# Start-up staging of the one-hot tables and the first-layer weights: new scratch homes, reload order and first-step schedule

A Trainium2 kernel in raw Bass, reviewed for correctness before it was run.

## The reference

~~~python
import numpy as np
import jax
import jax.numpy as jnp
def _softmax(x, axis=-1):
    return jax.nn.softmax(x, axis=axis)
def _gelu(x):
    return jax.nn.gelu(x, approximate=True)
def _silu(x):
    return jax.nn.silu(x)
def _sigmoid(x):
    return jax.nn.sigmoid(x)
def _layernorm(x, axis=-1, eps=1e-05):
    m = jnp.mean(x, axis=axis, keepdims=True)
    v = jnp.var(x, axis=axis, keepdims=True)
    return (x - m) / jnp.sqrt(v + eps)
def _scatter_add(tgt, idx, src, axis=0):
    return tgt.at[idx].add(src)
def _segment_sum(src, seg, n):
    return jax.ops.segment_sum(src, seg, n)
kernel_name = 'mk_dlrm_tower_d1_rec_r8_64daf3'
def setup_inputs(seed: int=0):
    np.random.seed(seed)
    _w = jnp.asarray
    def _rec_inputs():
        import jax
        import jax.numpy as jnp
        _tk = jax.random.key(seed)
        ids = jnp.stack([jax.random.randint(jax.random.fold_in(_tk, 200 + f), (2048,), 0, v, jnp.int32) for f, v in enumerate([12500, 1250, 125000, 1000, 12500, 1000, 1000, 1000, 1000, 1250, 1250, 1000, 12500, 12500, 1250, 1000, 12500, 12500, 1000, 1250, 1000, 12500, 1250, 12500, 1250, 1250])], axis=1)
        tbl_0 = 0.05 * jax.random.normal(jax.random.fold_in(_tk, 500 + 0), (12500, 128), jnp.float32)
        tbl_1 = 0.05 * jax.random.normal(jax.random.fold_in(_tk, 500 + 1), (1250, 128), jnp.float32)
        tbl_2 = 0.05 * jax.random.normal(jax.random.fold_in(_tk, 500 + 2), (125000, 128), jnp.float32)
        tbl_3 = 0.05 * jax.random.normal(jax.random.fold_in(_tk, 500 + 3), (1000, 128), jnp.float32)
        tbl_4 = 0.05 * jax.random.normal(jax.random.fold_in(_tk, 500 + 4), (12500, 128), jnp.float32)
        tbl_5 = 0.05 * jax.random.normal(jax.random.fold_in(_tk, 500 + 5), (1000, 128), jnp.float32)
        tbl_6 = 0.05 * jax.random.normal(jax.random.fold_in(_tk, 500 + 6), (1000, 128), jnp.float32)
        tbl_7 = 0.05 * jax.random.normal(jax.random.fold_in(_tk, 500 + 7), (1000, 128), jnp.float32)
        tbl_8 = 0.05 * jax.random.normal(jax.random.fold_in(_tk, 500 + 8), (1000, 128), jnp.float32)
        tbl_9 = 0.05 * jax.random.normal(jax.random.fold_in(_tk, 500 + 9), (1250, 128), jnp.float32)
        tbl_10 = 0.05 * jax.random.normal(jax.random.fold_in(_tk, 500 + 10), (1250, 128), jnp.float32)
        tbl_11 = 0.05 * jax.random.normal(jax.random.fold_in(_tk, 500 + 11), (1000, 128), jnp.float32)
        tbl_12 = 0.05 * jax.random.normal(jax.random.fold_in(_tk, 500 + 12), (12500, 128), jnp.float32)
        tbl_13 = 0.05 * jax.random.normal(jax.random.fold_in(_tk, 500 + 13), (12500, 128), jnp.float32)
        tbl_14 = 0.05 * jax.random.normal(jax.random.fold_in(_tk, 500 + 14), (1250, 128), jnp.float32)
        tbl_15 = 0.05 * jax.random.normal(jax.random.fold_in(_tk, 500 + 15), (1000, 128), jnp.float32)
        tbl_16 = 0.05 * jax.random.normal(jax.random.fold_in(_tk, 500 + 16), (12500, 128), jnp.float32)
        tbl_17 = 0.05 * jax.random.normal(jax.random.fold_in(_tk, 500 + 17), (12500, 128), jnp.float32)
        tbl_18 = 0.05 * jax.random.normal(jax.random.fold_in(_tk, 500 + 18), (1000, 128), jnp.float32)
        tbl_19 = 0.05 * jax.random.normal(jax.random.fold_in(_tk, 500 + 19), (1250, 128), jnp.float32)
        tbl_20 = 0.05 * jax.random.normal(jax.random.fold_in(_tk, 500 + 20), (1000, 128), jnp.float32)
        tbl_21 = 0.05 * jax.random.normal(jax.random.fold_in(_tk, 500 + 21), (12500, 128), jnp.float32)
        tbl_22 = 0.05 * jax.random.normal(jax.random.fold_in(_tk, 500 + 22), (1250, 128), jnp.float32)
        tbl_23 = 0.05 * jax.random.normal(jax.random.fold_in(_tk, 500 + 23), (12500, 128), jnp.float32)
        tbl_24 = 0.05 * jax.random.normal(jax.random.fold_in(_tk, 500 + 24), (1250, 128), jnp.float32)
        tbl_25 = 0.05 * jax.random.normal(jax.random.fold_in(_tk, 500 + 25), (1250, 128), jnp.float32)
        _rk = jax.random.fold_in(_tk, 7)
        r_dense_output = -0.000520686 + 1.00062 * jax.random.normal(jax.random.fold_in(_rk, 101), (2048, 128), jnp.float32)
        W_top1 = 0.0405887 * jax.random.normal(jax.random.fold_in(_tk, 801), (607, 512), jnp.float32)
        W_top2 = 0.0441942 * jax.random.normal(jax.random.fold_in(_tk, 802), (512, 256), jnp.float32)
        W_top3 = 0.0625 * jax.random.normal(jax.random.fold_in(_tk, 803), (256, 1), jnp.float32)
        b_top1 = jnp.zeros((512,), jnp.float32)
        b_top2 = jnp.zeros((256,), jnp.float32)
        return (r_dense_output, ids, tbl_0, tbl_1, tbl_2, tbl_3, tbl_4, tbl_5, tbl_6, tbl_7, tbl_8, tbl_9, tbl_10, tbl_11, tbl_12, tbl_13, tbl_14, tbl_15, tbl_16, tbl_17, tbl_18, tbl_19, tbl_20, tbl_21, tbl_22, tbl_23, tbl_24, tbl_25, W_top1, b_top1, W_top2, b_top2, W_top3)
    r_dense_output, ids, tbl_0, tbl_1, tbl_2, tbl_3, tbl_4, tbl_5, tbl_6, tbl_7, tbl_8, tbl_9, tbl_10, tbl_11, tbl_12, tbl_13, tbl_14, tbl_15, tbl_16, tbl_17, tbl_18, tbl_19, tbl_20, tbl_21, tbl_22, tbl_23, tbl_24, tbl_25, W_top1, b_top1, W_top2, b_top2, W_top3 = _rec_inputs()
    def _L0_rec_setup():
        import jax, jax.numpy as jnp
        import numpy as np
        B, NUM_SPARSE, D = (2048, 26, 128)
        key = jax.random.key(seed)
        k1, k2 = jax.random.split(key)
        dense_output = jax.random.normal(k1, (B, D), dtype=jnp.float32)
        embeddings = jax.random.normal(k2, (B, NUM_SPARSE, D), dtype=jnp.float32)
        return {'dense_output': dense_output, 'embeddings': embeddings}
    _L0_rec_all = _L0_rec_setup()
    _L0_rec_in = {k: v for k, v in _L0_rec_all.items() if k in ()}
    del _L0_rec_all
    return {'r_dense_output': r_dense_output, 'ids': ids, 'tbl_0': tbl_0, 'tbl_1': tbl_1, 'tbl_2': tbl_2, 'tbl_3': tbl_3, 'tbl_4': tbl_4, 'tbl_5': tbl_5, 'tbl_6': tbl_6, 'tbl_7': tbl_7, 'tbl_8': tbl_8, 'tbl_9': tbl_9, 'tbl_10': tbl_10, 'tbl_11': tbl_11, 'tbl_12': tbl_12, 'tbl_13': tbl_13, 'tbl_14': tbl_14, 'tbl_15': tbl_15, 'tbl_16': tbl_16, 'tbl_17': tbl_17, 'tbl_18': tbl_18, 'tbl_19': tbl_19, 'tbl_20': tbl_20, 'tbl_21': tbl_21, 'tbl_22': tbl_22, 'tbl_23': tbl_23, 'tbl_24': tbl_24, 'tbl_25': tbl_25, 'W_top1': W_top1, 'b_top1': b_top1, 'W_top2': W_top2, 'b_top2': b_top2, 'W_top3': W_top3}
def reference(r_dense_output, ids, tbl_0, tbl_1, tbl_2, tbl_3, tbl_4, tbl_5, tbl_6, tbl_7, tbl_8, tbl_9, tbl_10, tbl_11, tbl_12, tbl_13, tbl_14, tbl_15, tbl_16, tbl_17, tbl_18, tbl_19, tbl_20, tbl_21, tbl_22, tbl_23, tbl_24, tbl_25, W_top1, b_top1, W_top2, b_top2, W_top3):
    import jax
    import jax.numpy as jnp
    def _L0_rec_ref(dense_output, embeddings):
        import jax, jax.numpy as jnp
        import numpy as np
        B, NUM_SPARSE, D = (2048, 26, 128)
        combined = jnp.concatenate([dense_output[:, None, :], embeddings], axis=1)
        interactions = jnp.einsum('bfd,bgd->bfg', combined, combined)
        F = combined.shape[1]
        iu, ju = jnp.triu_indices(F, k=1)
        interactions_flat = interactions[:, iu, ju]
        return jnp.concatenate([dense_output, interactions_flat], axis=1)
    e = jnp.stack([tbl_0[ids[:, 0]], tbl_1[ids[:, 1]], tbl_2[ids[:, 2]], tbl_3[ids[:, 3]], tbl_4[ids[:, 4]], tbl_5[ids[:, 5]], tbl_6[ids[:, 6]], tbl_7[ids[:, 7]], tbl_8[ids[:, 8]], tbl_9[ids[:, 9]], tbl_10[ids[:, 10]], tbl_11[ids[:, 11]], tbl_12[ids[:, 12]], tbl_13[ids[:, 13]], tbl_14[ids[:, 14]], tbl_15[ids[:, 15]], tbl_16[ids[:, 16]], tbl_17[ids[:, 17]], tbl_18[ids[:, 18]], tbl_19[ids[:, 19]], tbl_20[ids[:, 20]], tbl_21[ids[:, 21]], tbl_22[ids[:, 22]], tbl_23[ids[:, 23]], tbl_24[ids[:, 24]], tbl_25[ids[:, 25]]], axis=1)
    z = _L0_rec_ref(r_dense_output, e)
    z = z.reshape(z.shape[0], -1)
    h = jnp.concatenate([z, r_dense_output], axis=1)
    h = jnp.maximum(h @ W_top1 + b_top1, 0.0)
    h = jnp.maximum(h @ W_top2 + b_top2, 0.0)
    y = h @ W_top3
    return y
_drawn_inputs = setup_inputs
def setup_inputs(seed=0):
    import zlib
    import numpy as np
    out = dict(_drawn_inputs(seed))
    spreads = {'b_top1': (0.0, 0.1), 'b_top2': (0.0, 0.1)}
    factors = {}
    for name, (base, spread) in spreads.items():
        noise = np.random.default_rng([zlib.crc32(name.encode()), seed]).standard_normal(out[name].shape)
        drawn = base * np.exp(spread * noise) if base else spread * noise
        out[name] = jnp.asarray(drawn.astype(out[name].dtype))
    for name, factor in factors.items():
        out[name] = (out[name] * factor).astype(out[name].dtype)
    return out
~~~

## The kernel before

This version passed the check below.

~~~python
from contextlib import ExitStack
import concourse.bass as bass
import numpy as np
from concourse import mybir
P = 128
B, D = 2048, 128
TABLES = 26
SLOTS = TABLES + 1
TILES = B // P
PAIR = 2 * P
STEPS = B // PAIR
ONEHOT_TABLES = [3, 5, 6, 7, 8, 11, 15, 18, 20, 1]
ROWS_OF = {3: 1000, 5: 1000, 6: 1000, 7: 1000, 8: 1000, 11: 1000, 15: 1000, 18: 1000, 20: 1000, 1: 1250}
GATHERED = [t for t in range(TABLES) if t not in ONEHOT_TABLES]
ONE, GATH = len(ONEHOT_TABLES), len(GATHERED)
SLOT_TABLES = GATHERED + ONEHOT_TABLES
CHUNK_ROWS = 125
CHUNKS = [ROWS_OF[t] // CHUNK_ROWS for t in ONEHOT_TABLES]
CHUNK_BASE = [sum(CHUNKS[:u]) for u in range(ONE)]
ALL_CHUNKS = sum(CHUNKS)
HALVES = 2
HALF = [c // HALVES for c in CHUNKS]
ONEHOT_BUFFERS = 4
UNIT_HALVES = HALVES * ONE
GROUP = 4
GROUPS = [range(s, s + GROUP) for s in range(0, GATH, GROUP)]
assert GATH % GROUP == 0
NG = len(GROUPS)
FIRST_ONEHOT = 1 + GATH
SPAN = 32
SHARE = P // SPAN
QUADS = P // SHARE
HALF_QUADS = QUADS // 2
SIDE = SLOTS - 1
PAIRS = SLOTS * (SLOTS - 1) // 2
TWOS = SIDE // 2
FILLED = TWOS * (TWOS + 1)
COLUMNS = 3 * P // 2
LANES = 2 * QUADS
H1, H2 = 512, 256
N1 = H1 // P
TURNS = [list(range(m, min(m + 4, TWOS))) for m in range(0, TWOS, 4)]
NT = len(TURNS)
WORK = 3
PAIR_FILLS = [(0, 1), (2,)]
TURN_BANK = [(n + 1) % WORK for n in range(NT)]
PAIR_BANK = [2, 1]
H1_BANK = [0, 1]
H2_BANK = 0
GRAM_BANK = [[2, 0], [2, 1]]
SPLIT_PRODUCTS = [(0, 0), (1, 0), (0, 1)]
AHEAD = 2
IN_EMB_T = 7
TURNS_ACT, TURNS_DVE = [n for n in range(NT) if n % 2 == 0], [n for n in range(NT) if n % 2]
def pair_base(m):
    return m * (m + 1)
def build(nc, dense_t, ids, ids_t, tables, w1, w2, b2, w3, y):
    f32, f32r, f16, i32 = mybir.dt.float32, mybir.dt.float32r, mybir.dt.float16, mybir.dt.int32
    ALU = mybir.AluOpType
    ACT = mybir.ActivationFunctionType
    ids_v = ids.rearrange("(p t) f -> p t f", t=TILES)
    ctx = ExitStack()
    with ctx:
        def sb(name, shape, dt=f32):
            return ctx.enter_context(nc.sbuf_tensor(name, shape, dt))
        def sem(name):
            return ctx.enter_context(nc.semaphore(name))
        emb = sb("emb", [P, 2, GATH, D])
        emb_t = sb("emb_t", [P, 2, P, SPAN])
        ids_sb = sb("ids_sb", [P, 2, TABLES], i32)
        dense_sb = sb("dense_sb", [P, PAIR])
        dense_in = sb("dense_in", [P, 2, PAIR], f32r)
        hi = sb("hi", [CHUNK_ROWS, ALL_CHUNKS, D], f32r)
        lo = sb("lo", [CHUNK_ROWS, ALL_CHUNKS, D], f32r)
        onehot = sb("onehot", [CHUNK_ROWS, ONEHOT_BUFFERS, max(HALF), PAIR], f32r)
        ids_b = sb("ids_b", [P, ONE, PAIR], i32)
        row_i = {c: sb(f"row_i{c}", [P, c], i32) for c in sorted(set(CHUNKS))}
        ident = sb("ident", [P, P])
        gram = sb("gram", [P, SIDE, 2, QUADS])
        pairs_home = sb("pairs", [P, max(SHARE * COLUMNS, max(CHUNKS) * D)])
        pairs = pairs_home[:, 0:SHARE * COLUMNS].rearrange("l (j c) -> l j c", j=SHARE)
        top_in = sb("top_in", [P, 4, 2, PAIR], f32r)
        w1_sb = [sb(f"w1_{part}", [P, 4, H1], f32r) for part in ("hi", "lo")]
        w2_sb = [sb(f"w2_{part}", [P, N1, H2], f32r) for part in ("hi", "lo")]
        w1_twice = sb("w1_twice", [P, H1])
        w3_sb = sb("w3_sb", [P, H2])
        b2_sb = sb("b2_sb", [P, H2])
        h2 = sb("h2", [P, 2, H2])
        y_pair = sb("y_pair", [P, 2])
        y_sb = sb("y_sb", [P, 2 * AHEAD + TILES])
        pairs_in = [top_in[:, 1:4, a, :] for a in range(2)]
        h1_in = [[top_in[:, k, a, :] for k in (1, 2, 0, 3)] for a in range(2)]
        gram_row = gram[:, :, :, :].rearrange("p g t q -> p (g t q)")
        pairs_row = pairs_home[:, :]
        w1_dense = h2[:, :, :].rearrange("p a n -> p (a n)")
        w1_raw = gram_row[:, 0:3 * H1].rearrange("p (k n) -> p k n", k=3)
        w2_raw = pairs_row[:, 0:N1 * H2].rearrange("p (k n) -> p k n", k=N1)
        whole = CHUNKS[0] * D
        homes = [emb_t[:, :, :, :].rearrange("p t s f -> p (t s f)")[:, k * whole:(k + 1) * whole] for k in range(IN_EMB_T)]
        homes += [emb[:, 1, :, :].rearrange("p s d -> p (s d)")[:, k * whole:(k + 1) * whole] for k in range(2)]
        homes.append(pairs_row)
        raw = [home[0:CHUNK_ROWS, 0:c * D].rearrange("p (c d) -> p c d", c=c) for home, c in zip(homes, CHUNKS)]
        rows_ps = ctx.enter_context(nc.psum_tensor("rows_ps", [P, 2, PAIR], f32))
        oh_ps = [ctx.enter_context(nc.psum_tensor(f"oh_ps{k}", [P, 2, PAIR], f32)) for k in range(2)]
        tr_ps = [ctx.enter_context(nc.psum_tensor(f"tr_ps{k}", [P, GROUP, P], f32)) for k in range(2)]
        row_f = {c: rows_ps[:, k, 0:c] for k, c in enumerate(row_i)}
        work_ps = [ctx.enter_context(nc.psum_tensor(f"work_ps{k}", [P, 4 * P], f32)) for k in range(WORK)]
        ids_ready = [sem(f"ids_ready{i}") for i in range(2)]
        gathered = [[sem(f"gathered{i}_{g}") for g in range(NG)] for i in range(2)]
        table_ready = [sem(f"table_ready{u}") for u in range(ONE)]
        ids_b_ready = [sem(f"ids_b_ready{k}") for k in range(ONE // 2)]
        dense_ready = sem("dense_ready")
        w1_ready = sem("w1_ready")
        w1_dense_ready = sem("w1_dense_ready")
        w2_ready = sem("w2_ready")
        vectors_ready = sem("vectors_ready")
        zeroed = sem("zeroed")
        consts_made = sem("consts_made")
        rows_made = sem("rows_made")
        pads_made = sem("pads_made")
        columns_made = sem("columns_made")
        hi_made = sem("hi_made")
        lo_made = sem("lo_made")
        w1_summed = sem("w1_summed")
        w_hi_made = sem("w_hi_made")
        w_lo_made = sem("w_lo_made")
        onehot_ready = sem("onehot_ready")
        onehot_used = sem("onehot_used")
        onehot_moved = sem("onehot_moved")
        transposed = sem("transposed")
        slots_moved = sem("slots_moved")
        dense_put = sem("dense_put")
        gram_ready = sem("gram_ready")
        gram_moved = sem("gram_moved")
        turned = sem("turned")
        pairs_act = sem("pairs_act")
        pairs_dve = sem("pairs_dve")
        pairs_turned = sem("pairs_turned")
        dense_hi_made = sem("dense_hi_made")
        dense_lo_made = sem("dense_lo_made")
        pairs_hi_made = sem("pairs_hi_made")
        pairs_lo_made = sem("pairs_lo_made")
        h1_ready = sem("h1_ready")
        h1_hi_made = sem("h1_hi_made")
        h1_lo_made = sem("h1_lo_made")
        h2_ready = sem("h2_ready")
        h2_biased = sem("h2_biased")
        h2_folded = sem("h2_folded")
        y_made = sem("y_made")
        y_stored = sem("y_stored")
        gather_begun, turn_begun = sem("gather_begun"), sem("turn_begun")
        LAST = STEPS - 1
        def turned_pairs(f):
            n = len(PAIR_FILLS[f])
            return work_ps[PAIR_BANK[f]][:, 0:n * PAIR].rearrange("k (j a q) -> k a j q", a=n, j=SHARE)
        def h1_parts(f):
            return [top_in[:, 1:3, a, :] if f == 0 else top_in[:, 0:4:3, a, :] for a in range(2)]
        block = ctx.enter_context(nc.Block())
        @block.sync
        def _(sp):
            def load_ids(tile, i):
                sp.dma_start(ids_sb[:, i:i + 1, :], ids_v[:, bass.ds(tile, 1), :]).then_inc(ids_ready[i], 16)
            def load_table(u):
                table = tables[ONEHOT_TABLES[u]].rearrange("(p c) d -> p c d", c=CHUNKS[u])
                for rows in (slice(0, 112), slice(112, CHUNK_ROWS)):
                    sp.dma_start(raw[u][rows, :, :], table[rows, :, :]).then_inc(table_ready[u], 16)
            def spread_ids(b, k):
                sp.dma_start(ids_b[:, 2 * k:2 * k + 2, :], ids_t[bass.ds(b, 1), 2 * k:2 * k + 2, :].to_broadcast([P, 2, PAIR]))\
                  .then_inc(ids_b_ready[k], 16)
            def load_dense(b):
                sp.dma_start(dense_sb[:, :], dense_t[:, bass.ds(b * PAIR, PAIR)]).then_inc(dense_ready, 16)
            load_ids(0, 0)
            for u in range(ONE):
                load_table(u)
                if u == 3:
                    load_ids(1, 1)
                if u % 2 and u + 1 < ONE:
                    spread_ids(0, (u + 1) // 2)
            load_dense(0)
            sp.dma_start(w1_raw, w1[D:D + 3 * P, :].rearrange("(k p) n -> p k n", p=P)).then_inc(w1_ready, 16)
            sp.dma_start(w1_dense, w1[0:D, :]).then_inc(w1_dense_ready, 16)
            sp.dma_start(w1_twice[:, :], w1[D + 3 * P:D + 3 * P + D, :]).then_inc(w1_dense_ready, 16)
            sp.dma_start(b2_sb[:, :], b2.rearrange("(a n) -> a n", a=1).to_broadcast([P, H2])).then_inc(vectors_ready, 16)
            sp.dma_start(w3_sb[:, :], w3.rearrange("(a n) o -> a (n o)", a=1).to_broadcast([P, H2]))\
              .then_inc(vectors_ready, 16)
            sp.wait_ge(lo_made, ONE)
            sp.dma_start(w2_raw, w2.rearrange("(k p) n -> p k n", p=P)).then_inc(w2_ready, 16)
            with sp.Fori(1, STEPS) as b:
                for k in range(2):
                    sp.wait_ge(onehot_ready, b * UNIT_HALVES + ((2 * k + 2) * HALVES - UNIT_HALVES))
                    spread_ids(b, k)
                for g in range(NG):
                    sp.wait_ge(gathered[0][g], b * (16 * GROUP))
                load_ids(b * 2, 0)
                for k in range(2, ONE // 2):
                    sp.wait_ge(onehot_ready, b * UNIT_HALVES + ((2 * k + 2) * HALVES - UNIT_HALVES))
                    spread_ids(b, k)
                for g in range(NG):
                    sp.wait_ge(gathered[1][g], b * (16 * GROUP))
                load_ids(b * 2 + 1, 1)
                sp.wait_ge(dense_put, b)
                sp.wait_ge(dense_lo_made, b)
                load_dense(b)
            sp.wait_ge(y_made, STEPS + 1)
            sp.dma_start(y.rearrange("(p t) o -> p (t o)", t=TILES), y_sb[:, 2 * AHEAD:]).then_inc(y_stored, 16)
            sp.wait_ge(y_stored, 16)
        @block.gpsimd
        def _(pool):
            pool.memset(ident[:, :], 0.0).then_inc(zeroed, 1)
            for c in row_i:
                pool.iota(row_i[c][:, :], pattern=[[1, c]], base=0, channel_multiplier=c).then_inc(consts_made, 1)
            pool.wait_ge(zeroed, 1)
            pool.affine_select(out=ident[:, :], in_=ident[:, :], compare_op=ALU.not_equal, fill=1.0, base=0,
                               pattern=[[-1, P]], channel_multiplier=1).then_inc(consts_made, 1)
            def gather(i, g):
                for s in GROUPS[g]:
                    t = GATHERED[s]
                    pool.indirect_dma_start(
                        emb[:, i, s, :], None, tables[t],
                        bass.IndirectOffsetOnAxis(ap=ids_sb[:, i, t:t + 1], axis=0),
                    ).then_inc(gathered[i][g], 16)
            for i in range(2):
                pool.wait_ge(ids_ready[i], 16)
                for g in range(NG):
                    if i == 1 and g % 2 == 0:
                        pool.wait_ge(lo_made, IN_EMB_T + g // 2 + 1)
                        pool.sem_inc(gather_begun, 1)
                    gather(i, g)
            with pool.Fori(1, STEPS) as b:
                for i in range(2):
                    pool.wait_ge(ids_ready[i], b * 16 + 16)
                    for g in range(NG):
                        if g % 2 == 0:
                            pool.wait_ge(transposed, b * (2 * NG) + (i * NG + g + 2 - 2 * NG))
                            pool.sem_inc(gather_begun, 1)
                        gather(i, g)
        @block.scalar
        def _(act):
            act.dma_start(ids_b[:, 0:2, :], ids_t[0:1, 0:2, :].to_broadcast([P, 2, PAIR])).then_inc(ids_b_ready[0], 16)
            def table_hi(u):
                place = slice(CHUNK_BASE[u], CHUNK_BASE[u] + CHUNKS[u])
                act.wait_ge(table_ready[u], 32)
                act.activation(hi[:, place, :], raw[u], ACT.Copy).then_inc(hi_made, 1)
            def take_onehot(b, u):
                act.wait_ge(onehot_used, b * UNIT_HALVES + HALVES * (u + 1))
                act.activation(emb_t[:, :, :, FIRST_ONEHOT + u],
                               oh_ps[u % 2][:, 0, :].rearrange("d (t p) -> d t p", t=2), ACT.Copy)\
                   .then_inc(onehot_moved, 1)
            def put_dense(b):
                act.wait_ge(dense_ready, b * 16 + 16)
                act.activation(emb_t[:, :, :, 0], dense_sb[:, :].rearrange("d (t p) -> d t p", t=2), ACT.Copy)\
                   .then_inc(dense_put, 1)
            def dense_hi(b):
                act.activation(dense_in[:, 0, :], dense_sb[:, :], ACT.Copy).then_inc(dense_hi_made, 1)
            def take_slots(b, i, g):
                act.wait_ge(transposed, b * (2 * NG) + (i * NG + g + 1))
                act.activation(emb_t[:, i, :, 1 + GROUP * g:1 + GROUP * (g + 1)],
                               tr_ps[g % 2][:, :, :].rearrange("d f p -> d p f"), ACT.Copy).then_inc(slots_moved, 1)
            def take_gram(b, i, u):
                act.wait_ge(gram_ready, b * 4 + (2 * i + u + 1))
                act.activation(gram[:, :, i, u * HALF_QUADS:(u + 1) * HALF_QUADS],
                               work_ps[GRAM_BANK[i][u]].rearrange("r (q g) -> r g q", g=SPAN)[:, 0:SIDE, :], ACT.Copy)\
                   .then_inc(gram_moved, 1)
            def take_turn(b, n):
                act.wait_ge(turned, b * NT + (n + 1))
                for k, m in enumerate(TURNS[n]):
                    last = act.activation(
                        pairs[:, :, pair_base(m):pair_base(m + 1)],
                        work_ps[TURN_BANK[n]][:, k * P:(k + 1) * P].rearrange("l (j f) -> l j f", j=SHARE)[:, :, 0:2 * m + 2],
                        ACT.Copy)
                last.then_inc(pairs_act, 1)
            def pairs_hi(b, f):
                act.wait_ge(pairs_turned, b * 2 + (f + 1))
                ks = PAIR_FILLS[f]
                act.activation(pairs_in[0][:, ks[0]:ks[-1] + 1, :].rearrange("k a (q j) -> k a q j", j=SHARE),
                               turned_pairs(f).rearrange("k a j q -> k a q j"), ACT.Copy).then_inc(pairs_hi_made, 1)
            def relu_hi(b, f):
                act.wait_ge(h1_ready, b * 2 + (f + 1))
                act.activation(h1_parts(f)[0], work_ps[H1_BANK[f]].rearrange("p (a n) -> p a n", a=2), ACT.Relu)\
                   .then_inc(h1_hi_made, 1)
            for u in range(IN_EMB_T):
                table_hi(u)
            act.wait_ge(lo_made, IN_EMB_T)
            for u in range(ONE):
                if u + IN_EMB_T < ONE:
                    table_hi(u + IN_EMB_T)
                take_onehot(0, u)
                if u == 0:
                    take_slots(0, 0, 0)
                    take_slots(0, 0, 1)
                if u == 1:
                    take_slots(0, 0, 2)
                    take_slots(0, 0, 3)
                if u == 3:
                    act.wait_ge(w1_ready, 16)
                    act.activation(w1_sb[0][:, 0:3, :], w1_raw, ACT.Copy).then_inc(w_hi_made, 1)
                if u == 7:
                    act.wait_ge(pads_made, 1)
                    put_dense(0)
                    dense_hi(0)
                    take_slots(0, 1, 0)
                    take_slots(0, 1, 1)
                if u == 8:
                    take_slots(0, 1, 2)
                    take_slots(0, 1, 3)
            act.wait_ge(w_lo_made, 1)
            for i in range(2):
                for u in range(2):
                    take_gram(0, i, u)
            act.wait_ge(w1_summed, 1)
            act.activation(w1_sb[0][:, 3, :], w1_dense, ACT.Copy).then_inc(w_hi_made, 1)
            act.wait_ge(w2_ready, 16)
            act.activation(w2_sb[0][:, :, :], w2_raw, ACT.Copy).then_inc(w_hi_made, 1)
            act.wait_ge(columns_made, 2)
            with act.Fori(1, STEPS) as b:
                take_onehot(b, 0)
                take_slots(b, 0, 0)
                take_slots(b, 0, 1)
                take_onehot(b, 1)
                take_slots(b, 0, 2)
                take_slots(b, 0, 3)
                put_dense(b)
                take_onehot(b, 2)
                take_turn(b - 1, 0)
                take_onehot(b, 3)
                take_turn(b - 1, 2)
                take_onehot(b, 4)
                take_onehot(b, 5)
                for f in range(2):
                    pairs_hi(b - 1, f)
                take_onehot(b, 6)
                take_onehot(b, 7)
                take_slots(b, 1, 0)
                take_slots(b, 1, 1)
                take_onehot(b, 8)
                take_slots(b, 1, 2)
                take_slots(b, 1, 3)
                relu_hi(b - 1, 0)
                take_onehot(b, 9)
                relu_hi(b - 1, 1)
                dense_hi(b)
                for i in range(2):
                    for u in range(2):
                        take_gram(b, i, u)
            for n in TURNS_ACT:
                take_turn(LAST, n)
            for f in range(2):
                pairs_hi(LAST, f)
            for f in range(2):
                relu_hi(LAST, f)
        @block.vector
        def _(dve):
            dve.wait_ge(consts_made, len(row_i) + 1)
            for c in row_i:
                last = dve.tensor_copy(row_f[c], row_i[c][:, :])
            last.then_inc(rows_made, 1)
            dve.wait_ge(rows_made, 1)
            def make_onehot(b, u, s):
                n = HALVES * u + s
                h = HALF[u]
                if s == 0 and u % 2 == 0:
                    dve.wait_ge(ids_b_ready[u // 2], b * 16 + 16)
                if not (isinstance(b, int) and b * UNIT_HALVES + n < ONEHOT_BUFFERS):
                    dve.wait_ge(onehot_used, b * UNIT_HALVES + (n + 1 - ONEHOT_BUFFERS))
                dve.tensor_tensor(
                    onehot[:, n % ONEHOT_BUFFERS, 0:h, :],
                    ids_b[0:CHUNK_ROWS, u, :].unsqueeze(1).to_broadcast([CHUNK_ROWS, h, PAIR]),
                    row_f[CHUNKS[u]][0:CHUNK_ROWS, s * h:(s + 1) * h].unsqueeze(2).to_broadcast([CHUNK_ROWS, h, PAIR]),
                    ALU.is_equal).then_inc(onehot_ready, 1)
            def make_table(b, u):
                for s in range(HALVES):
                    make_onehot(b, u, s)
            def table_lo(u):
                place = slice(CHUNK_BASE[u], CHUNK_BASE[u] + CHUNKS[u])
                dve.wait_ge(hi_made, u + 1)
                dve.tensor_tensor(lo[:, place, :], raw[u], hi[:, place, :].bitcast(f32), ALU.subtract)\
                   .then_inc(lo_made, 1)
            def dense_lo(b):
                dve.wait_ge(dense_hi_made, b + 1)
                dve.tensor_tensor(dense_in[:, 1, :], dense_sb[:, :], dense_in[:, 0, :].bitcast(f32),
                                  ALU.subtract).then_inc(dense_lo_made, 1)
            def take_turn(b, n):
                dve.wait_ge(turned, b * NT + (n + 1))
                for k, m in enumerate(TURNS[n]):
                    last = dve.tensor_copy(
                        pairs[:, :, pair_base(m):pair_base(m + 1)],
                        work_ps[TURN_BANK[n]][:, k * P:(k + 1) * P].rearrange("l (j f) -> l j f", j=SHARE)[:, :, 0:2 * m + 2])
                last.then_inc(pairs_dve, 1)
            def pairs_lo(b, f):
                dve.wait_ge(pairs_hi_made, b * 2 + (f + 1))
                ks = PAIR_FILLS[f]
                hi_part, lo_part = (pairs_in[a][:, ks[0]:ks[-1] + 1, :].rearrange("k a (q j) -> k a q j", j=SHARE)
                                    for a in range(2))
                dve.tensor_tensor(lo_part, turned_pairs(f).rearrange("k a j q -> k a q j"), hi_part.bitcast(f32),
                                  ALU.subtract).then_inc(pairs_lo_made, 1)
            def relu_lo(b, f):
                dve.wait_ge(h1_hi_made, b * 2 + (f + 1))
                hi_part, lo_part = h1_parts(f)
                dve.scalar_tensor_tensor(lo_part, work_ps[H1_BANK[f]].rearrange("p (a n) -> p a n", a=2), 0.0,
                                         hi_part.bitcast(f32), ALU.max, ALU.subtract).then_inc(h1_lo_made, 1)
            def last_layer(b):
                dve.wait_ge(h2_ready, b + 1)
                dve.wait_ge(y_made, b + 1)
                dve.tensor_tensor(h2[:, :, :], work_ps[H2_BANK].rearrange("p (t n) -> p t n", t=2),
                                  b2_sb[:, :].unsqueeze(1).to_broadcast([P, 2, H2]), ALU.add).then_inc(h2_biased, 1)
                dve.wait_ge(h2_biased, b + 2)
                for t in range(2):
                    dve.scalar_tensor_tensor(h2[:, t, :], h2[:, t, :], 0.0, w3_sb[:, :], ALU.max, ALU.mult,
                                             accum_out=y_pair[:, t:t + 1]).then_inc(h2_folded, 1)
                dve.wait_ge(h2_folded, b * 2 + 2)
                dve.tensor_copy(y_sb[:, bass.ds(b * 2 + 2 * AHEAD, 2)], y_pair[:, :]).then_inc(y_made, 1)
            def first_onehot(u):
                dve.wait_ge(lo_made, u + 1)
                make_table(0, u)
            for u in range(IN_EMB_T):
                table_lo(u)
                if u < 2:
                    first_onehot(u)
            for u in range(2, ONE):
                first_onehot(u)
                if u - 2 + IN_EMB_T < ONE:
                    table_lo(u - 2 + IN_EMB_T)
                if u == 6:
                    dve.wait_ge(w_hi_made, 1)
                    dve.tensor_tensor(w1_sb[1][:, 0:3, :], w1_raw, w1_sb[0][:, 0:3, :].bitcast(f32),
                                      ALU.subtract).then_inc(w_lo_made, 1)
                if u == 7:
                    dve.memset(emb_t[:, :, :, SLOTS:SPAN], 0.0).then_inc(pads_made, 1)
            make_table(1, 0)
            dve.wait_ge(w1_dense_ready, 2 * 16)
            dve.tensor_tensor(w1_dense, w1_dense, w1_twice[:, :], ALU.add).then_inc(w1_summed, 1)
            make_table(1, 1)
            dense_lo(0)
            dve.wait_ge(w_hi_made, 2)
            dve.wait_ge(w1_summed, 1)
            dve.tensor_tensor(w1_sb[1][:, 3, :], w1_dense, w1_sb[0][:, 3, :].bitcast(f32), ALU.subtract)\
               .then_inc(w_lo_made, 1)
            dve.wait_ge(w_hi_made, 3)
            dve.tensor_tensor(w2_sb[1][:, :, :], w2_raw, w2_sb[0][:, :, :].bitcast(f32), ALU.subtract)\
               .then_inc(w_lo_made, 1)
            dve.wait_ge(w_lo_made, 3)
            dve.memset(pairs[:, :, FILLED:FILLED + 1], 1.0).then_inc(columns_made, 1)
            dve.memset(pairs[:, :, FILLED + 1:COLUMNS], 0.0).then_inc(columns_made, 1)
            dve.wait_ge(columns_made, 2)
            dve.wait_ge(vectors_ready, 2 * 16)
            dve.sem_inc(y_made, 1)
            with dve.Fori(1, STEPS) as b:
                make_table(b, 2)
                make_table(b, 3)
                take_turn(b - 1, 1)
                make_table(b, 4)
                take_turn(b - 1, 3)
                make_table(b, 5)
                with dve.If(b > 1):
                    last_layer(b - 2)
                make_table(b, 6)
                make_table(b, 7)
                for f in range(2):
                    pairs_lo(b - 1, f)
                make_table(b, 8)
                make_table(b, 9)
                relu_lo(b - 1, 0)
                with dve.If(b < LAST):
                    make_table(b + 1, 0)
                relu_lo(b - 1, 1)
                dense_lo(b)
                with dve.If(b < LAST):
                    make_table(b + 1, 1)
            for n in TURNS_DVE:
                take_turn(LAST, n)
            last_layer(LAST - 1)
            for f in range(2):
                pairs_lo(LAST, f)
            for f in range(2):
                relu_lo(LAST, f)
            last_layer(LAST)
        @block.tensor
        def _(pe):
            pe.wait_ge(consts_made, len(row_i) + 1)
            pe.sem_inc(onehot_moved, AHEAD)
            pe.sem_inc(slots_moved, AHEAD)
            pe.sem_inc(pairs_lo_made, AHEAD)
            pe.sem_inc(h1_lo_made, 2 * AHEAD)
            pe.sem_inc(pairs_act, AHEAD)
            pe.sem_inc(h2_biased, 1)
            def unit(b, u):
                pe.wait_ge(onehot_moved, b * ONE + (u - 1 + AHEAD))
                for s in range(HALVES):
                    pe.wait_ge(onehot_ready, b * UNIT_HALVES + (HALVES * u + s + 1))
                    for c in range(HALF[u]):
                        chunk = s * HALF[u] + c
                        for part in (hi, lo):
                            mm = pe.matmul(oh_ps[u % 2][:, 0, :], part[:, CHUNK_BASE[u] + chunk, :],
                                           onehot[:, (HALVES * u + s) % ONEHOT_BUFFERS, c, :],
                                           start=chunk == 0 and part is hi, stop=chunk == CHUNKS[u] - 1 and part is lo)
                    mm.then_inc(onehot_used, 1)
            def transposes(b, i, g):
                pe.wait_ge(gathered[i][g], b * (16 * GROUP) + 16 * GROUP)
                n = i * NG + g
                pe.wait_ge(slots_moved, b * (2 * NG) + (n - 1 + AHEAD))
                for k, s in enumerate(GROUPS[g]):
                    t = pe.transpose(tr_ps[g % 2][:, k, :], emb[:, i, s, :], ident[:, :])
                t.then_inc(transposed, 1)
            def gram_products(b, i, u):
                if (i, u) == (0, 0):
                    pe.wait_ge(onehot_moved, b * ONE + (ONE + AHEAD))
                    pe.wait_ge(dense_put, b + 1)
                    pe.wait_ge(slots_moved, b * (2 * NG) + (2 * NG + AHEAD))
                    pe.wait_ge(pairs_lo_made, b * 2 + (AHEAD - 1))
                if (i, u) == (0, 1):
                    pe.wait_ge(h1_lo_made, b * 2 + (2 * AHEAD - 1))
                if (i, u) == (1, 0):
                    pe.wait_ge(gram_moved, b * 4 + 1)
                if (i, u) == (1, 1):
                    pe.wait_ge(h1_lo_made, b * 2 + 2 * AHEAD)
                for q in range(HALF_QUADS):
                    for j in range(SHARE):
                        sample = (u * HALF_QUADS + q) * SHARE + j
                        mm = pe.matmul(work_ps[GRAM_BANK[i][u]][j * SPAN:(j + 1) * SPAN, q * SPAN:q * SPAN + SIDE],
                                       emb_t[:, i, sample, :], emb_t[:, i, sample, 1:SLOTS], start=True, stop=True)
                mm.then_inc(gram_ready, 1)
            def turn(b, n):
                if n == 0:
                    pe.wait_ge(gram_moved, b * 4 + 4)
                if n >= WORK:
                    pe.wait_ge(pairs_act, b * len(TURNS_ACT) + (TURNS_ACT.index(n - WORK) + 1 + AHEAD))
                if n in (0, WORK):
                    pe.sem_inc(turn_begun, 1)
                for k, m in enumerate(TURNS[n]):
                    t = pe.transpose(work_ps[TURN_BANK[n]][:, k * P:(k + 1) * P],
                                     gram[:, 2 * m:2 * m + 2, :, :].rearrange("f a t q -> f (a t q)"), ident[:, :])
                t.then_inc(turned, 1)
            def turn_pairs(b):
                pe.wait_ge(pairs_act, b * len(TURNS_ACT) + (len(TURNS_ACT) + AHEAD))
                pe.wait_ge(pairs_dve, b * len(TURNS_DVE) + len(TURNS_DVE))
                pe.sem_inc(turn_begun, 1)
                for j in range(SHARE):
                    t = pe.transpose(work_ps[PAIR_BANK[0]][:, j * P:(j + 1) * P], pairs[:, j, 0:P], ident[:, :])
                t.then_inc(pairs_turned, 1)
                for j in range(SHARE):
                    col = slice(j * LANES, (j + 1) * LANES)
                    pe.transpose(work_ps[PAIR_BANK[1]][0:LANES, col], pairs[0:LANES, j, P:COLUMNS], ident[0:LANES, 0:LANES])
                for j in range(SHARE):
                    col = slice(j * LANES, (j + 1) * LANES)
                    t = pe.matmul(work_ps[PAIR_BANK[1]][LANES:P, col], pairs[:, j, P:COLUMNS], ident[:, LANES:P],
                                  start=True, stop=True)
                t.then_inc(pairs_turned, 1)
            def h1_out(n):
                return work_ps[H1_BANK[n // 2]][:, (n % 2) * PAIR:(n % 2 + 1) * PAIR]
            def first(b, f):
                whole = [(3, n) for n in (0, 1)] + [(k, n) for k in range(3) for n in (0, 1)]
                halves = [(k, n) for k in range(2) for n in (2, 3)] + [(k, n) for k in (3, 2) for n in (2, 3)]
                order = (whole, halves)[f]
                if f == 0:
                    pe.wait_ge(dense_lo_made, b + 1)
                    pe.wait_ge(h2_biased, b + 1)
                for k, n in order:
                    if f == 0 and n == 0 and k in (0, 1):
                        pe.wait_ge(pairs_lo_made, b * 2 + (k + 1 + AHEAD))
                    for w, x in SPLIT_PRODUCTS:
                        mm = pe.matmul(h1_out(n), w1_sb[w][:, k, n * P:(n + 1) * P],
                                       dense_in[:, x, :] if k == 3 else pairs_in[x][:, k, :],
                                       start=(k, n, w, x) == (*order[0], 0, 0),
                                       stop=(k, n, w, x) == (*order[-1], *SPLIT_PRODUCTS[-1]))
                    if f == 1 and (k, n) in ((1, 3), order[-1]):
                        mm.then_inc(h1_ready, 1)
            def second(b):
                for t in range(2):
                    for k in range(N1):
                        if t == 0 and k % 2 == 0:
                            pe.wait_ge(h1_lo_made, b * 2 + (k // 2 + 1 + 2 * AHEAD))
                        for w, x in SPLIT_PRODUCTS:
                            mm = pe.matmul(work_ps[H2_BANK][:, t * H2:(t + 1) * H2], h1_in[x][k][:, t * P:(t + 1) * P],
                                           w2_sb[w][:, k, :], start=k == 0 and (w, x) == (0, 0),
                                           stop=k == N1 - 1 and (w, x) == SPLIT_PRODUCTS[-1])
                mm.then_inc(h2_ready, 1)
            with pe.Fori(0, STEPS) as b:
                unit(b, 0)
                transposes(b, 0, 0)
                transposes(b, 0, 1)
                unit(b, 1)
                transposes(b, 0, 2)
                transposes(b, 0, 3)
                unit(b, 2)
                with pe.If(b > 0):
                    turn(b - 1, 0)
                    turn(b - 1, 1)
                unit(b, 3)
                with pe.If(b > 0):
                    turn(b - 1, 2)
                    turn(b - 1, 3)
                unit(b, 4)
                with pe.If(b > 1):
                    pe.wait_ge(pairs_act, b * len(TURNS_ACT) + AHEAD)
                    second(b - 2)
                unit(b, 5)
                with pe.If(b > 0):
                    turn_pairs(b - 1)
                unit(b, 6)
                unit(b, 7)
                transposes(b, 1, 0)
                transposes(b, 1, 1)
                unit(b, 8)
                transposes(b, 1, 2)
                transposes(b, 1, 3)
                with pe.If(b > 0):
                    first(b - 1, 0)
                unit(b, 9)
                with pe.If(b > 0):
                    first(b - 1, 1)
                for i in range(2):
                    for u in range(2):
                        gram_products(b, i, u)
            for n in range(NT):
                turn(LAST, n)
            pe.wait_ge(pairs_act, STEPS * len(TURNS_ACT) + AHEAD)
            second(LAST - 1)
            turn_pairs(LAST)
            for f in range(2):
                first(LAST, f)
            second(LAST)
def kernel(**inputs):
    import concourse.bacc as bacc
    from concourse.bass_utils import run_bass_kernel_spmd
    nc = bacc.Bacc("TRN2", target_bir_lowering=False, num_devices=1, dynamic_dma_scratch_size=8192)
    arrays = {}
    def give(name, a):
        a = np.ascontiguousarray(a)
        arrays[name] = a
        return nc.dram_tensor(name, a.shape, mybir.dt.from_np(a.dtype), kind="ExternalInput").ap()
    ids = np.asarray(inputs["ids"])
    w1 = np.asarray(inputs["W_top1"])
    slot_feature = [0] + [1 + t for t in SLOT_TABLES]
    blank = np.zeros((1, H1), w1.dtype)
    bias = np.asarray(inputs["b_top1"])[None]
    def weights(a, c):
        if c >= FILLED:
            return bias if c == FILLED and a == 0 else blank
        m = next(m for m in range(TWOS) if c < pair_base(m + 1))
        f, g = c - pair_base(m), 2 * m + 1 + a
        if f >= g:
            return blank
        i, j = sorted((slot_feature[f], slot_feature[g]))
        row = D + i * SLOTS - i * (i + 1) // 2 + j - i - 1
        return w1[row:row + 1]
    places = [(0, c) for c in range(P)] + [(1, c) for c in range(P)]
    places += [(a, c) for a in range(2) for c in range(P, COLUMNS)]
    w1 = np.concatenate([w1[:D]] + [weights(a, c) for a, c in places] + [w1[D + PAIRS:]])
    ids_t = ids[:, ONEHOT_TABLES].reshape(P, STEPS, 2, ONE).transpose(1, 3, 2, 0).reshape(STEPS, ONE, PAIR)
    dense_t = np.asarray(inputs["r_dense_output"]).reshape(P, TILES, D).transpose(2, 1, 0).reshape(D, B)
    args = [give("dense_t", dense_t), give("ids", ids), give("ids_t", ids_t)]
    args.append([give(f"table{t}", inputs[f"tbl_{t}"]) for t in range(TABLES)])
    args += [give("w1", w1), give("w2", inputs["W_top2"]),
             give("b2", inputs["b_top2"]), give("w3", inputs["W_top3"])]
    y = nc.dram_tensor("y", (B, 1), mybir.dt.float32, kind="ExternalOutput").ap()
    build(nc, *args, y)
    r = run_bass_kernel_spmd(nc, [arrays], core_ids=[0])
    return r.results[0]["y"]
~~~

## The change

The start-up phase stages ten raw embedding tables in buffers that are idle at that point, so they can be split into hi and lo parts. The new version places two of them in `emb[:, 1]`, three in `emb_t`, and cycles the other five through `gram` and `pairs`, each reload waiting until the previous tenant is split. This frees `emb[:, 1]` and `emb_t` early, so the second tile's gathers and the first one-hot evacuations start sooner. The weight splits, pads and dense input are moved to fill waiting time inside the first step.

~~~diff
--- before.py
+++ after.py
@@ -49,9 +49,10 @@
 H2_BANK = 0
 GRAM_BANK = [[2, 0], [2, 1]]
 SPLIT_PRODUCTS = [(0, 0), (1, 0), (0, 1)]
 AHEAD = 2
-IN_EMB_T = 7
+IN_EMB, IN_EMB_T = 2, 3
+OWN_HOMES = IN_EMB + IN_EMB_T
 TURNS_ACT, TURNS_DVE = [n for n in range(NT) if n % 2 == 0], [n for n in range(NT) if n % 2]
 def pair_base(m):
     return m * (m + 1)
 def build(nc, dense_t, ids, ids_t, tables, w1, w2, b2, w3, y):
@@ -95,11 +96,11 @@
         w1_dense = h2[:, :, :].rearrange("p a n -> p (a n)")
         w1_raw = gram_row[:, 0:3 * H1].rearrange("p (k n) -> p k n", k=3)
         w2_raw = pairs_row[:, 0:N1 * H2].rearrange("p (k n) -> p k n", k=N1)
         whole = CHUNKS[0] * D
-        homes = [emb_t[:, :, :, :].rearrange("p t s f -> p (t s f)")[:, k * whole:(k + 1) * whole] for k in range(IN_EMB_T)]
-        homes += [emb[:, 1, :, :].rearrange("p s d -> p (s d)")[:, k * whole:(k + 1) * whole] for k in range(2)]
-        homes.append(pairs_row)
+        homes = [emb[:, 1, :, :].rearrange("p s d -> p (s d)")[:, k * whole:(k + 1) * whole] for k in range(IN_EMB)]
+        homes += [emb_t[:, :, :, :].rearrange("p t s f -> p (t s f)")[:, k * whole:(k + 1) * whole] for k in range(IN_EMB_T)]
+        homes += [(gram_row, pairs_row)[k % 2] for k in range(ONE - OWN_HOMES)]
         raw = [home[0:CHUNK_ROWS, 0:c * D].rearrange("p (c d) -> p c d", c=c) for home, c in zip(homes, CHUNKS)]
         rows_ps = ctx.enter_context(nc.psum_tensor("rows_ps", [P, 2, PAIR], f32))
         oh_ps = [ctx.enter_context(nc.psum_tensor(f"oh_ps{k}", [P, 2, PAIR], f32)) for k in range(2)]
         tr_ps = [ctx.enter_context(nc.psum_tensor(f"tr_ps{k}", [P, GROUP, P], f32)) for k in range(2)]
@@ -170,21 +171,24 @@
             def load_dense(b):
                 sp.dma_start(dense_sb[:, :], dense_t[:, bass.ds(b * PAIR, PAIR)]).then_inc(dense_ready, 16)
             load_ids(0, 0)
             for u in range(ONE):
+                if u >= OWN_HOMES + 2:
+                    sp.wait_ge(lo_made, u - 1)
                 load_table(u)
-                if u == 3:
+                if u == 2:
                     load_ids(1, 1)
                 if u % 2 and u + 1 < ONE:
                     spread_ids(0, (u + 1) // 2)
-            load_dense(0)
-            sp.dma_start(w1_raw, w1[D:D + 3 * P, :].rearrange("(k p) n -> p k n", p=P)).then_inc(w1_ready, 16)
-            sp.dma_start(w1_dense, w1[0:D, :]).then_inc(w1_dense_ready, 16)
-            sp.dma_start(w1_twice[:, :], w1[D + 3 * P:D + 3 * P + D, :]).then_inc(w1_dense_ready, 16)
+                if u + 1 == OWN_HOMES + 2:
+                    load_dense(0)
+                    sp.dma_start(w1_dense, w1[0:D, :]).then_inc(w1_dense_ready, 16)
+                    sp.dma_start(w1_twice[:, :], w1[D + 3 * P:D + 3 * P + D, :]).then_inc(w1_dense_ready, 16)
             sp.dma_start(b2_sb[:, :], b2.rearrange("(a n) -> a n", a=1).to_broadcast([P, H2])).then_inc(vectors_ready, 16)
             sp.dma_start(w3_sb[:, :], w3.rearrange("(a n) o -> a (n o)", a=1).to_broadcast([P, H2]))\
               .then_inc(vectors_ready, 16)
             sp.wait_ge(lo_made, ONE)
+            sp.dma_start(w1_raw, w1[D:D + 3 * P, :].rearrange("(k p) n -> p k n", p=P)).then_inc(w1_ready, 16)
             sp.dma_start(w2_raw, w2.rearrange("(k p) n -> p k n", p=P)).then_inc(w2_ready, 16)
             with sp.Fori(1, STEPS) as b:
                 for k in range(2):
                     sp.wait_ge(onehot_ready, b * UNIT_HALVES + ((2 * k + 2) * HALVES - UNIT_HALVES))
@@ -220,12 +224,12 @@
                         bass.IndirectOffsetOnAxis(ap=ids_sb[:, i, t:t + 1], axis=0),
                     ).then_inc(gathered[i][g], 16)
             for i in range(2):
                 pool.wait_ge(ids_ready[i], 16)
+                if i == 1:
+                    pool.wait_ge(lo_made, IN_EMB)
+                    pool.sem_inc(gather_begun, 1)
                 for g in range(NG):
-                    if i == 1 and g % 2 == 0:
-                        pool.wait_ge(lo_made, IN_EMB_T + g // 2 + 1)
-                        pool.sem_inc(gather_begun, 1)
                     gather(i, g)
             with pool.Fori(1, STEPS) as b:
                 for i in range(2):
                     pool.wait_ge(ids_ready[i], b * 16 + 16)
@@ -277,41 +281,43 @@
             def relu_hi(b, f):
                 act.wait_ge(h1_ready, b * 2 + (f + 1))
                 act.activation(h1_parts(f)[0], work_ps[H1_BANK[f]].rearrange("p (a n) -> p a n", a=2), ACT.Relu)\
                    .then_inc(h1_hi_made, 1)
-            for u in range(IN_EMB_T):
+            for u in range(OWN_HOMES):
                 table_hi(u)
-            act.wait_ge(lo_made, IN_EMB_T)
+            act.wait_ge(lo_made, OWN_HOMES)
             for u in range(ONE):
-                if u + IN_EMB_T < ONE:
-                    table_hi(u + IN_EMB_T)
                 take_onehot(0, u)
+                if 1 <= u and u - 1 + OWN_HOMES < ONE:
+                    table_hi(u - 1 + OWN_HOMES)
                 if u == 0:
                     take_slots(0, 0, 0)
                     take_slots(0, 0, 1)
                 if u == 1:
                     take_slots(0, 0, 2)
                     take_slots(0, 0, 3)
-                if u == 3:
-                    act.wait_ge(w1_ready, 16)
-                    act.activation(w1_sb[0][:, 0:3, :], w1_raw, ACT.Copy).then_inc(w_hi_made, 1)
-                if u == 7:
+                if u == 5:
                     act.wait_ge(pads_made, 1)
                     put_dense(0)
                     dense_hi(0)
+                if u == 6:
+                    act.wait_ge(w1_summed, 1)
+                    act.activation(w1_sb[0][:, 3, :], w1_dense, ACT.Copy).then_inc(w_hi_made, 1)
+                if u == 7:
                     take_slots(0, 1, 0)
                     take_slots(0, 1, 1)
                 if u == 8:
+                    act.wait_ge(w1_ready, 16)
+                    act.activation(w1_sb[0][:, 0:3, :], w1_raw, ACT.Copy).then_inc(w_hi_made, 1)
                     take_slots(0, 1, 2)
                     take_slots(0, 1, 3)
-            act.wait_ge(w_lo_made, 1)
-            for i in range(2):
-                for u in range(2):
-                    take_gram(0, i, u)
-            act.wait_ge(w1_summed, 1)
-            act.activation(w1_sb[0][:, 3, :], w1_dense, ACT.Copy).then_inc(w_hi_made, 1)
+            act.wait_ge(w_lo_made, 2)
+            take_gram(0, 0, 0)
             act.wait_ge(w2_ready, 16)
             act.activation(w2_sb[0][:, :, :], w2_raw, ACT.Copy).then_inc(w_hi_made, 1)
+            take_gram(0, 0, 1)
+            take_gram(0, 1, 0)
+            take_gram(0, 1, 1)
             act.wait_ge(columns_made, 2)
             with act.Fori(1, STEPS) as b:
                 take_onehot(b, 0)
                 take_slots(b, 0, 0)
@@ -411,31 +417,31 @@
                 dve.tensor_copy(y_sb[:, bass.ds(b * 2 + 2 * AHEAD, 2)], y_pair[:, :]).then_inc(y_made, 1)
             def first_onehot(u):
                 dve.wait_ge(lo_made, u + 1)
                 make_table(0, u)
-            for u in range(IN_EMB_T):
+            for u in range(OWN_HOMES):
                 table_lo(u)
                 if u < 2:
                     first_onehot(u)
             for u in range(2, ONE):
                 first_onehot(u)
-                if u - 2 + IN_EMB_T < ONE:
-                    table_lo(u - 2 + IN_EMB_T)
-                if u == 6:
+                if 3 <= u and u - 3 + OWN_HOMES < ONE:
+                    table_lo(u - 3 + OWN_HOMES)
+                if u == 5:
+                    dve.memset(emb_t[:, :, :, SLOTS:SPAN], 0.0).then_inc(pads_made, 1)
+                    dve.wait_ge(w1_dense_ready, 2 * 16)
+                    dve.tensor_tensor(w1_dense, w1_dense, w1_twice[:, :], ALU.add).then_inc(w1_summed, 1)
+                if u == 8:
+                    dense_lo(0)
                     dve.wait_ge(w_hi_made, 1)
-                    dve.tensor_tensor(w1_sb[1][:, 0:3, :], w1_raw, w1_sb[0][:, 0:3, :].bitcast(f32),
-                                      ALU.subtract).then_inc(w_lo_made, 1)
-                if u == 7:
-                    dve.memset(emb_t[:, :, :, SLOTS:SPAN], 0.0).then_inc(pads_made, 1)
+                    dve.wait_ge(w1_summed, 1)
+                    dve.tensor_tensor(w1_sb[1][:, 3, :], w1_dense, w1_sb[0][:, 3, :].bitcast(f32), ALU.subtract)\
+                       .then_inc(w_lo_made, 1)
+            dve.wait_ge(w_hi_made, 2)
+            dve.tensor_tensor(w1_sb[1][:, 0:3, :], w1_raw, w1_sb[0][:, 0:3, :].bitcast(f32), ALU.subtract)\
+               .then_inc(w_lo_made, 1)
             make_table(1, 0)
-            dve.wait_ge(w1_dense_ready, 2 * 16)
-            dve.tensor_tensor(w1_dense, w1_dense, w1_twice[:, :], ALU.add).then_inc(w1_summed, 1)
             make_table(1, 1)
-            dense_lo(0)
-            dve.wait_ge(w_hi_made, 2)
-            dve.wait_ge(w1_summed, 1)
-            dve.tensor_tensor(w1_sb[1][:, 3, :], w1_dense, w1_sb[0][:, 3, :].bitcast(f32), ALU.subtract)\
-               .then_inc(w_lo_made, 1)
             dve.wait_ge(w_hi_made, 3)
             dve.tensor_tensor(w2_sb[1][:, :, :], w2_raw, w2_sb[0][:, :, :].bitcast(f32), ALU.subtract)\
                .then_inc(w_lo_made, 1)
             dve.wait_ge(w_lo_made, 3)
~~~

## The check

The check is the build for the chip, then a run in the instruction-level simulator with its race detector on. The run must end, and the outputs must be finite and agree with the reference within bounds. The ways it can end:

A. it passes
B. a data race: two accesses to the same memory (SBUF, PSUM or DRAM) that nothing orders, a PSUM bank conflict among them
C. a semaphore race: a wait that different increments can meet, or an increment or clear that is not ordered with a wait and can change what the wait sees
D. deadlock or hang: instructions wait on each other for ever, whether the build finds the cycle, the simulator stops, or the run times out
E. NaN or inf turns up in an output or on the way
F. wrong values: finite, but they differ from the reference by more than the check allows
G. a read of memory that was never written or still holds another tile's data, or an access out of bounds
H. the build refuses the kernel: no space, an operand or instruction that the hardware rules do not allow, or a check of the builder such as low-precision accumulation
I. the chip stops the program with an error

## The review, before the run

Arithmetic and allocations are unchanged. The risk lies in reuse of the homes, renumbered semaphore counts, and a start-up cycle.

**Homes.** There are 2+3+5 = 10, matching `CHUNKS`.
- u=0,1 fill `emb[:, 1]` (2048 columns).
- u=2..4 take `emb_t` columns 0..3071.
- u=5,7,9 use `gram_row` (1664 columns; u=9 needs 1280).
- u=6,8 use `pairs_row` (1280 columns).

**Reloads.** `sp.wait_ge(lo_made, u - 1)` demands 6, 7, 8 for u=7, 8, 9, so tables 5, 6, 7 are split. DVE's `table_lo` waits `hi_made >= u+1`, so ACT's read of the same home is covered too. `w1_raw` (gram) and `w2_raw` (pairs) follow `lo_made >= 10`. Safe.

**`emb[:, 1]`.** Pool waits `lo_made >= IN_EMB` = 2 before tile 1's gathers, and only tables 0 and 1 live there. `gather_begun` is never waited on, so fewer increments do no harm. Each group still collects 4×16 = 64.

**`emb_t`.** ACT waits `lo_made >= 5` before `take_onehot(0, 0)`, covering tables 2..4. DVE's pad memset at u=5 follows `first_onehot(5)`, which waits `lo_made >= 6`. It touches columns 27..31, disjoint from ACT's concurrent columns. PE reads after `dense_put`, which follows `pads_made`.

**Gram over `w1_raw`.** This is the least trusted place, because the weight order was swapped.
- ACT's `w_hi_made` is now 1 = dense block (u=6), 2 = `w1_raw` (u=8), 3 = w2.
- DVE waits 1, 2, 3 before the matching lo parts, in that order.
- `w_lo_made` 2 is therefore the `w1_raw` subtraction, and ACT waits 2 before `take_gram(0, 0, 0)`.
- `pairs` is memset only after `w_lo_made >= 3`, and ACT's `take_turn` follows `columns_made >= 2`.

**Weights to PE.** `first(0, 0)` begins with k=3 and has no direct weight wait. PE has already passed `turn_pairs(0)`, which needs `pairs_dve >= 2`. DVE reaches those increments only after `w_hi_made >= 3` and `w_lo_made >= 3`. Moving `dense_lo(0)` earlier does not weaken this.

**Cycle hunt, start-up.**
- DVE does lo 0..4 and one-hots 0,1 (n=0..3, no buffer wait) without PE.
- ACT does hi 5..9 at u=1..5; DVE does lo 5..9 at u=3..7. Each lo precedes its `first_onehot`.
- hi 7 (ACT u=3) needs load 7, hence lo 5 (DVE u=3), hence hi 6th count (ACT u=1) and `onehot_used >= 4` (unit 1). No loop.
- hi 8 needs lo 6 (DVE u=4, unit 2). hi 9 needs lo 7 (DVE u=5, unit 3). PE units 2 and 3 need moved counts of only 1 and 2.
- DVE u=5 waits `w1_dense_ready >= 32`; those loads are issued at SP u=6, before SP's first wait. ACT's `pads_made` (u=5) and `w1_summed` (u=6) come from DVE u=5.
- ACT u=8 waits `w1_ready`, needing lo 9 from DVE u=7, which needs units up to 5 and ACT u=5. Satisfied.
- `spread_ids(0, 4)` sits behind `lo_made >= 6` and is needed only at DVE u=8. `load_ids(1, 1)` precedes all SP waits.
- After the loop ACT waits `w_lo_made >= 2`, which DVE gives before `make_table(1, 0)`. PE's `gram_products(0, 1, 0)` gets `gram_moved >= 1` from the first `take_gram`. w2's load depends only on `lo_made`. No cycle.

**Other semaphores.** `lo_made`, `w_hi_made`, `w_lo_made` each have one producing engine in program order. Multi-DMA semaphores are awaited at full totals (32, 64).

**PSUM.** Bank map and the `onehot_moved`, `slots_moved` and `gram_moved` guards are unchanged. ACT still evacuates in PE's order.

**Uninitialised reads.** Raw reads stop at partition 125. `w1_raw` loads all 128, and all `gram` columns are written before `turn`.

**`w1_dense` in `h2`.** ACT and DVE are done before `last_layer` writes it, through `w_hi_made` and `w_lo_made`.

**Residual doubt.** Up to 32 gathers may now be queued with no transpose wait between them, but the first sixteen were already issued without one.

Chances: A 92%, B 3%, C 1%, D 2%, E 0.5%, F 0.5%, G 0.5%, H 0.5%, I 0%.

Forecast: A

## The result

The version passed the check. It also gave the right result on a Trainium2 chip.

## An earlier try

An earlier version of this change failed with a data race:

~~~text
RaceCondition: Single-core race (core 0)
WRITE(emb_t) without proper synchronization with prior op READ(emb_t) which is DVE instruction #9, but this WRITE is only synchronized with DVE instructions through #6.
Prior Instruction I-660 : DVE TensorTensor wait:S[hi_made]>=3 out=[dt.float32r@lo_set+2048:[[10496, 125], [1, 1024]]] in=[dt.float32@emb_t_set:[[8192, 125], [1, 1024]], dt.float32@hi_set+2048:[[10496, 125], [1, 1024]]] op=AluOpType.subtract  update:S[lo_made]++1
Current Instruction I-665 : DVE Memset out=[dt.float32@emb_t_set+27:[[8192, 128], [32, 256], [1, 5]]] mode=Const constant=0  update:S[pads_made]++1
~~~

From that version to this one:

~~~diff
--- before.py
+++ after.py
@@ -422,12 +422,12 @@
                 table_lo(u)
                 if u < 2:
                     first_onehot(u)
-            dve.memset(emb_t[:, :, :, SLOTS:SPAN], 0.0).then_inc(pads_made, 1)
             for u in range(2, ONE):
                 first_onehot(u)
                 if 3 <= u and u - 3 + OWN_HOMES < ONE:
                     table_lo(u - 3 + OWN_HOMES)
                 if u == 5:
+                    dve.memset(emb_t[:, :, :, SLOTS:SPAN], 0.0).then_inc(pads_made, 1)
                     dve.wait_ge(w1_dense_ready, 2 * 16)
                     dve.tensor_tensor(w1_dense, w1_dense, w1_twice[:, :], ALU.add).then_inc(w1_summed, 1)
                 if u == 8:
~~~

## Which parts matter

Each of these was run through the same check:

- the change without its part at lines 174 to 182 (from `load_table(u)`) of the kernel before: failed with a data race ("RaceCondition: Single-core race (core 0) / WRITE(gram) without proper synchronization with prior op WRITE(gram) that updates table_ready5 to 16, but this WRITE only waited on table_ready5 >= 0. Both are SDMA packets (numbered per (queue, engine) ring, over the whole run, in the order their producers registered them): prior is packets on HWDGE queue of SP (qSPDynamicHW) engines 0,1,2,3,4,5,6,7,8,9,10,11,12,13,14,15 (#14 on engine 0); current is packets on HWDGE queue of SP (qSPDynamicHW) engines 0,1,2,3,4,5,6,7,8,9,10,11,12,13,14,15 (#19 on engine 0): sam")
- the change without its part at lines 301 to 314 (from `take_slots(0, 1, 0)`) of the kernel before: deadlocked ("DeadlockException: Deadlock detected! / simulate(): machine quiescent with 26 timeline(s) still parked — deadlock: /   core 0 I-1412: parked on DeviceAcquire { device: Engine { engine: PE, component: WAIT_STAGE }, role: OTHER, parts: DeviceParts { mask: 65535, mode: 0 } }")
- the change without its part at lines 415 to 437 (from `for u in range(IN_EMB_T):`) of the kernel before: deadlocked ("DeadlockException: Deadlock detected! / simulate(): machine quiescent with 22 timeline(s) still parked — deadlock: /   core 0 I-1292: parked on DeviceAcquire { device: Engine { engine: PE, component: WAIT_STAGE }, role: OTHER, parts: DeviceParts { mask: 65535, mode: 0 } }")

## Why

The change moves raw tables to other shared buffers, and the weight splits and the pads to other times. It passes because each buffer handover still has a wait that covers its last reader, and the waits in their new places form no cycle.

**Pads in `emb_t`.** Counting tables by their place u in `ONEHOT_TABLES`, tables 2, 3 and 4 sit in `emb_t`, and DVE zeroes columns 27 to 31 there. In the earlier try the memset stood right after the `OWN_HOMES` loop. Count DVE's instructions from 1: two row copies, lo(0), two one-hots, lo(1) as #6, two one-hots, lo(2) as #9. The last wait on `lo_made` before the memset was that of `first_onehot(1)`, `lo_made >= 2`, which covers #6. The race names exactly #9 against #6.

At u=5 the memset follows `dve.wait_ge(lo_made, u + 1)`, now 6, so lo(0) to lo(5) have ended. Issue order on one engine was not enough for the race detector.

**Reloading `gram` and `pairs`.** `homes += [(gram_row, pairs_row)[k % 2] for k in range(ONE - OWN_HOMES)]` puts tables 5, 7 and 9 in `gram`, and 6 and 8 in `pairs`. `sp.wait_ge(lo_made, u - 1)` holds table 7 until lo(5) has ended. The chain from `table_ready` through `hi_made` to `lo_made` also covers the earlier load and ACT's read.

With the SP part left out, the run raced on `gram`. Packets #14 and #19 fit the first loads of tables 5 and 7, counting SP's DMAs from 0.

**ACT's weight order.** ACT now raises `w_hi_made` for the dense block at u=6, for `w1_raw` at u=8, then for w2. With the ACT part at lines 301 to 314 left out, the dense split stands after the loop. The `w1_raw` split is then missing altogether, since its old place at lines 294 to 296 is not restored, so DVE's later wait for `w_hi_made >= 3` could not be met either; the cycle below comes first.
- In code order, DVE's wait for `w_hi_made >= 1` at u=8 precedes `first_onehot(9)`.
- PE's unit 9 needs that one-hot.
- ACT's `take_onehot(0, 9)` precedes ACT's first `w_hi_made` increment and needs PE's unit 9.

So DVE waits for ACT, ACT for PE, and PE for DVE. The message names a PE instruction; this cycle is read from the code.

**DVE's order.** With the DVE part left out, DVE waits for `w_hi_made >= 1` at u=6, before its pad memset at u=7. ACT waits for `pads_made` at u=5, before its first `w_hi_made` at u=6. Each holds what the other needs. In the final code the memset and `w1_summed` come at DVE's u=5 and the wait at u=8.

**`gram` over `w1_raw`.** The `w1_raw` subtraction is now the second `w_lo_made`, so `act.wait_ge(w_lo_made, 2)` precedes `take_gram(0, 0, 0)`. Keeping the old 1 with all else as it stands would let ACT write `gram` while DVE may still read it. Not run.

**Early gathers into `emb[:, 1]`.** Only tables 0 and 1 live there, and `pool.wait_ge(lo_made, IN_EMB)` is 2. A wait for 1 would let gathers overwrite table 1. Not run.

**What stays open.** No run removes the Pool part alone or tries either of the two lower counts named above. The messages of the two deadlocks do not list the parked waits, so those cycles rest on the code.

## On a chip

The chip run gave the right result, so this version is not left to the simulator alone; what remains open is other timings, since nothing shown repeats that run. Whether the earlier try's race would have given wrong values on the chip is not shown. The Trainium skill's page "VectorE: DVE Perf Modes" measures stale same-engine reads after writes without a semaphore, while that race was a write after a read.

## The review in hindsight

The forecast was right, and the deciding step was the cycle hunt done trip by trip. It placed each `table_hi`, `table_lo` and reload on its u, then checked that "ACT's `pads_made` (u=5) and `w1_summed` (u=6) come from DVE u=5". The run without the DVE part turns on the first of those placements. The run without the ACT part turns on DVE's wait for `w_hi_made >= 1` at u=8; the review placed the matching increment at ACT's u=6 but did not state the trip of that wait.

The review also named the line that separates this version from the earlier try: the memset "follows `first_onehot(5)`, which waits `lo_made >= 6`". And it covered the reload waits whose removal raced on `gram`.

One small weakness is emphasis. It gave least trust to the swapped weight order over `gram`, and passed the pads in a few sentences, without saying that DVE's own issue order would not have satisfied the race detector on `emb_t`. The earlier try shows that this placement was fragile too. The argument it gave there was still sufficient.

## What to carry to other kernels

When a start-up phase gives a buffer a new temporary tenant, find the last reader of that tenant and the wait that covers it, even when reader and next writer are on one engine: a DVE memset raced with an earlier DVE subtract here. When several tenants rotate through one buffer, check that each reload waits for the end of the tenant before it. When work moves between trips on two engines, write down the trip of each increment and each wait on both sides; leaving out the moves on one side alone deadlocked in two runs.
